# A change to a kernel

A Trainium2 kernel in Tile for eight cores. Each change is traced through the code before it is run; then its result is given, and at the end why.

## The inputs

From the reference program:

~~~python
kernel_name = 'mk_vit_tower_d1_tok_img1024_r4_37e685'
~~~

The reference program's inputs, by name, type and shape, before any split over the cores:

~~~text
x: bfloat16 [64, 3, 96, 96]
L0_tok_W: bfloat16 [256, 768]
L0_tok_b: bfloat16 [256]
L0_tok_cls_token: bfloat16 [1, 1, 256]
L0_tok_pos_enc: bfloat16 [1, 37, 256]
L0_attn_time_mix_k: bfloat16 [256]
L0_attn_time_mix_v: bfloat16 [256]
L0_attn_time_mix_r: bfloat16 [256]
L0_attn_time_decay: bfloat16 [256]
L0_attn_time_first: bfloat16 [256]
L0_attn_Wk: bfloat16 [256, 256]
L0_attn_Wv: bfloat16 [256, 256]
L0_attn_Wr: bfloat16 [256, 256]
L0_attn_Wo: bfloat16 [256, 256]
L0_attn_ln_w: bfloat16 [256]
L0_attn_ln_b: bfloat16 [256]
L0_ffn_w_gate: bfloat16 [704, 256]
L0_ffn_w_up: bfloat16 [704, 256]
L0_ffn_w_down: bfloat16 [256, 704]
~~~

## The kernel

This version passes the check below. Lines that stand in the diff are not repeated here, as marked.

~~~python
import ml_dtypes
import numpy as np
from concourse import mybir
from concourse.masks import make_identity
BF = mybir.dt.bfloat16
F16 = mybir.dt.float16
F32R = mybir.dt.float32r
F32 = mybir.dt.float32
I32 = mybir.dt.int32
I16 = mybir.dt.int16
ALU = mybir.AluOpType
ACTF = mybir.ActivationFunctionType
AX = mybir.AxisListType
NB = 8
T = 37
NT = NB * T
TP = T + 1
NP = NB * TP
D = 256
TILES = [(0, 128), (128, 128), (256, 40)]
CHUNKS = [(0, 128), (128, 128), (256, 96), (352, 128), (480, 128), (608, 96)]
EPS = 1e-5
NUDGE = 1.0 - 2.0**-22
def input_shard_spec():
    rows4 = ("core_b", "hbm")
    allc = ("core_a", "core_b", "hbm")
    return {
        "x": (allc, None, None, None),
        "L0_attn_Wk": (rows4, "core_a"),
        "L0_attn_Wv": (rows4, "core_a"),
        "L0_attn_Wr": (rows4, "core_a"),
        "L0_attn_Wo": (rows4, "core_a"),
        "L0_attn_time_mix_k": ("core_a",),
        "L0_attn_time_mix_v": ("core_a",),
        "L0_attn_time_mix_r": ("core_a",),
        "L0_ffn_w_gate": (rows4, "core_a"),
        "L0_ffn_w_up": (rows4, "core_a"),
        "L0_ffn_w_down": (allc, None),
    }
def kernel(tc, ins, outs):
    nc = tc.nc
    out = outs[0]
    groups = [list(range(8))]
    onehot_np = np.zeros((39, NT), np.float32)
    for b in range(NB):
        for t in range(T):
            onehot_np[t, b * T + t] = 1.0
            onehot_np[37 if t else 38, b * T + t] = 1.0
    onehot_d = nc.inline_tensor(onehot_np.astype(ml_dtypes.bfloat16), name="onehotc")
    def step(g, times=1):
        for _ in range(times):
            next(g, None)
    ET = mybir.EngineType
    with (
        tc.sbuf_pool(name="sb", bufs=1) as sb,
        tc.sbuf_pool(name="wk", bufs=3) as wk,
        tc.psum_pool(name="ps", bufs=1) as ps,
    ):
        mm = lambda name, shape=(128, 2, 512), dt=F32: ps.tile(list(shape), dt, name=name, tag="mm2", bufs=3)
        tp = lambda shape, name, dt=BF: ps.tile(shape, dt, name=name, tag="tp", bufs=2)
        bc = lambda ap, n: ap.unsqueeze(2).broadcast_to([ap.shape[0], ap.shape[1], n])
        w_sb = sb.tile([128, 2, 768], BF, name="w_sb")
        x_sb = sb.tile([96, 3, 768], BF, name="x_sb")
        aw = sb.tile([64, 4, 128], BF, name="aw")
        qw = sb.tile([128, 688], BF, name="qw")
        tmix = sb.tile([128, 3], BF, name="tmix")
        pv = sb.tile([128, 8], BF, name="pv")
        posb = sb.tile([39, D], BF, name="posb")
# ... lines 69 to 94 stand in the diff
            nc.gpsimd.dma_start(
                out=tmix[:, i : i + 1], in_=ins["L0_attn_time_mix_" + n][:].rearrange("(p o) -> p o", o=1)
            )
# ... lines 98 to 183 stand in the diff
        qx = sb.tile([128, 43, 16], F32, name="qx")
        qm = sb.tile([128, 43, 16], BF, name="qm")
        qt = sb.tile([128, 43, 16], F32, name="qt")
        wq = sb.tile([128, 512], F32, name="wq")
        wqd = sb.tile([128, 176], BF, name="wqd")
        wd2 = sb.tile([32, 4, 176], BF, name="wd2")
        qwv = qw.rearrange("p (b e) -> p b e", e=16)
        C32 = 2.0**22
        nc.vector.tensor_reduce(qmax[:], qwv, AX.X, ALU.max, apply_absolute_value=True)
        nc.vector.tensor_scalar(qsc[:], qmax[:], 1.0 / 6.0, 1e-12, ALU.mult, ALU.max)
# ... lines 194 to 269 stand in the diff
        for m in range(2):
            for i, dst in ((0, kps), (1, rps), (2, vps)):
                for j in range(2):
# ... lines 273 to 279 stand in the diff
                        )
            S = wk.tile([128, NP], F32, name="S")
            nc.vector.tensor_tensor_scan(S[:], decf[:, m, :], kps[:, m, 0:NP], 0.0, ALU.mult, ALU.add)
            G = wk.tile([128, NP], F32, name="G")
            nc.vector.scalar_tensor_tensor(G[:], S[:], first[:, m : m + 1], kps[:, m, 0:NP], ALU.mult, ALU.add)
            th = wk.tile([128, NP], F32, name="th")
            nc.scalar.activation(th[:], rps[:, m, 0:NP], ACTF.Tanh, scale=0.5)
            VR = wk.tile([128, NP], F32, name="VR")
            nc.vector.scalar_tensor_tensor(VR[:], th[:], 1.0, vps[:, m, 0:NP], ALU.add, ALU.mult)
# ... lines 289 to 315 stand in the diff
                remote_sem=cc.sems[1],
                repeat="R p f -> S p R f",
            )
            cc.wait_inc(cc.sems[0], inc, acquire=[frcv[:]])
# ... lines 320 to 355 stand in the diff
                bm[0:n], hc[0:n].rearrange("p k i j -> p k j i"), AX.X, ALU.max, apply_absolute_value=True
            )
            yield
            sc = wk.tile([128, 2, 8], F32, name="sc")
            iv = wk.tile([128, 2, 8], F32, name="iv")
            nc.vector.tensor_scalar(sc[0:n], bm[0:n], r6[0:n, 0:1], 1e-12, ALU.mult, ALU.max)
            yield
            nc.vector.reciprocal(iv[0:n], sc[0:n])
            yield
            nc.vector.tensor_scalar(iv[0:n], iv[0:n], r6[0:n, 1:2], None, ALU.mult)
            yield
            bci = lambda a: a.unsqueeze(2).broadcast_to([n, 2, 16, 8])
            xn = wk.tile([128, 2, 16, 8], F32, name="xn")
            M = wk.tile([128, 2, 16, 8], BF, name="M")
            eng.tensor_tensor(xn[0:n], hc[0:n], bci(iv[0:n]), ALU.mult)
            nc.scalar.activation(M[0:n], xn[0:n], ACTF.Abs, scale=C32)
            yield
            nc.vector.tensor_scalar(M[0:n], M[0:n], 1.5 * C32, None, ALU.max)
            yield
            eng.tensor_tensor(xn[0:n], xn[0:n], M[0:n], ALU.add)
            yield
            eng.tensor_tensor(xn[0:n], xn[0:n], M[0:n], ALU.subtract)
            yield
            xq = wk.tile([128, 2, 16, 8], F32, name="xq")
            eng.tensor_tensor(xq[0:n], xn[0:n], bci(sc[0:n]), ALU.mult)
            xqp = tp([128, 2, 128], "xqp", F32)
            for k in range(2):
                nc.tensor.transpose(xqp[:, k, 0:n], xq[0:n, k].rearrange("p i j -> p (i j)"), ident32[0:n, 0:n])
            if i < 2:
                xqT = sb.tile([128, 2, 128], F32R, name="xqT_%d" % i)
                nc.scalar.copy(xqT[:, :, 0:n], xqp[:, :, 0:n])
                xqTs[i] = xqT
# ... lines 388 to 393 stand in the diff
                n = TILES[i][1]
                for w, dst in ((0, gps), (176, ups)):
                    for s in range(2):
                        for k in range(2):
                            nc.tensor.matmul(
                                dst[0:n, s, 0:352],
                                xqTs[i][:, k, 0:n],
                                frcv_v[:, 2 * s : 2 * s + 2, k, w : w + 176],
                                start=(k == 0),
                                stop=(k == 1),
                            )
                return gps[0:n, :, 0:352], ups[0:n, :, 0:352]
            gu = mm("gu2")
            for a, w in ((0, 0), (1, 176)):
                for s in range(2):
                    for k in range(2):
                        nc.tensor.matmul(
                            gu[0:104, a, 0:352],
                            xqz[:, k, 64 - 64 * s : 168 - 64 * s],
                            frcv_v[:, 2 * s : 2 * s + 2, k, w : w + 176],
                            start=(s == 0 and k == 0),
                            stop=(s == 1 and k == 1),
                        )
            return gu[0:104, 0:1, 0:352], gu[0:104, 1:2, 0:352]
        ocs = [sb.tile([128, 256], BF, name="oc%d" % i) for i in range(3)]
        orcvs = [sb.tile([128, 8, 256], BF, name="orcv%d" % i) for i in range(3)]
        def ffn(i):
            t0, n = TILES[i]
            H = 2 if i < 2 else 1
            p = n if i < 2 else 104
            B = 2 * H
            gv, uv = gate_up(i)
            sg = sb.tile([128, H, 352], F32, name="sg%d" % i)
            nc.scalar.activation(sg[0:p], gv, ACTF.Silu)
            yield
            hh = sb.tile([128, B, 16, 11], F32, name="hh%d" % i)
            nc.vector.tensor_tensor(hh[0:p].rearrange("p (a c) i j -> p a (c i j)", a=H), sg[0:p], uv, ALU.mult)
            yield
            bm = sb.tile([128, B, 11], F32, name="hbm%d" % i)
            nc.vector.tensor_reduce(
                bm[0:p], hh[0:p].rearrange("p a i j -> p a j i"), AX.X, ALU.max, apply_absolute_value=True
            )
            yield
            sc = sb.tile([128, B, 11], F32, name="hsc%d" % i)
            iv = sb.tile([128, B, 11], F32, name="hiv%d" % i)
            scb = sb.tile([128, B, 11], BF, name="hscb%d" % i)
            nc.vector.tensor_scalar(sc[0:p], bm[0:p], 1.0 / 6.0, 1e-12, ALU.mult, ALU.max)
            yield
            nc.vector.reciprocal(iv[0:p], sc[0:p])
            nc.gpsimd.tensor_copy(scb[0:p], sc[0:p])
            yield
            bci = lambda a: a.unsqueeze(2).broadcast_to([p, B, 16, 11])
            xn = sb.tile([128, B, 16, 11], F16, name="hxn%d" % i)
            M = sb.tile([128, B, 16, 11], BF, name="hM%d" % i)
            if i < 2:
                bx = lambda a, b: iv[0:p, a:b].unsqueeze(2).broadcast_to([p, b - a, 16, 11])
                nc.gpsimd.tensor_tensor(xn[0:p, 3:4], hh[0:p, 3:4], bx(3, 4), ALU.mult)
                nc.vector.tensor_tensor(xn[0:p, 0:3], hh[0:p, 0:3], bx(0, 3), ALU.mult)
            else:
                nc.gpsimd.tensor_tensor(xn[0:p], hh[0:p], bci(iv[0:p]), ALU.mult)
            nc.scalar.activation(M[0:p], xn[0:p], ACTF.Abs, scale=512.0)
            yield
            nc.vector.tensor_scalar(M[0:p], M[0:p], 768.0, None, ALU.max)
            yield
            nc.vector.tensor_tensor(xn[0:p], xn[0:p], M[0:p], ALU.add)
            yield
            nc.vector.tensor_tensor(xn[0:p], xn[0:p], M[0:p], ALU.subtract)
            yield
            hq = hqs[i]
            hqv = hq[0:p, 0 : B * 176].rearrange("p (a i j) -> p a i j", a=B, i=16)
            nc.vector.tensor_tensor(hqv, xn[0:p], bci(scb[0:p]), ALU.mult)
            C = 3 * H
            hqp = tp([128, C, 128], "hqp%d" % i)
            for ch in range(C):
                o = CHUNKS[ch][0]
                nc.tensor.transpose(hqp[:, ch, 0:p], hq[0:p, o : o + 128], ident[0:p, 0:p])
# ... lines 470 to 498 stand in the diff
            replica_groups=groups, shared_outs=[orcvs[i][0 : TILES[i][1]] for i in range(3)], sems=3
        ) as cc:
            incs = []
            for i, (t0, n) in enumerate(TILES):
                incs.append(
                    cc.remote_dma_broadcast_einops(
                        orcvs[i][0:n], ocs[i][0:n], remote_sem=cc.sems[i], repeat="R p f -> S p R f"
                    )
                )
            for i, (t0, n) in enumerate(TILES):
                cc.wait_inc(cc.sems[i], incs[i], acquire=[orcvs[i][0:n]])
        man.__exit__(None, None, None)
        of = out.rearrange("b t d -> (b t) d").rearrange("(r n) d -> n r d", r=8)
        for i, (t0, n) in enumerate(TILES):
            (nc.sync, nc.scalar, nc.sync)[i].dma_start(out=of[t0 : t0 + n], in_=orcvs[i][0:n])
~~~

## The check

Each version is built for the chip and then run in the instruction-level simulator with its race detector on. The run must end, and the outputs must be finite and agree with the reference within bounds. A version can fail by a data race, a semaphore race, a deadlock, NaN or inf, wrong values, a read of memory that it has not written, or a refusal by the build. The simulator fills memory that was never written with NaN and refuses most reads of bytes that still belong to an earlier tile. Tile gives a tile its slot at its first write; tiles of one tag take their slots in the order in which the code first writes them, while other ready work may be reordered; a deadlock over slots is found when the kernel is built. The race detector takes semaphore waits and drains, with what follows from them, as order. Queue order serves between TensorE's matmuls and transposes, except in the row-tile case below; on another engine it does not order a compute instruction's write after an earlier compute instruction's read, whatever the distance. It also counts as data races, when nothing orders them, two engines on one PSUM bank and 32-partition quadrant, reads included; two matmuls from different row tiles of one tiling mode into one bank and quadrant; and two Pool instructions in which different Q7 cores both read or both write the same 16 partitions, the cores being counted from each operand's start partition. A wait on an engine's compute instruction covers its earlier compute instructions. Most reads of SBUF or PSUM bytes last written under another tensor's name are refused, padding included.

## Change 1, to the kernel above

~~~diff
--- before.py
+++ after.py
@@ -69,26 +69,28 @@
         onehot = sb.tile([39, NT], BF, name="onehot")
         ident = sb.tile([128, 128], BF, name="ident")
         ident32 = sb.tile([128, 128], F32, name="ident32")
+        wmop = sb.tile([128, 512], BF, name="wmop")
+        man = tc.manual_schedule(engines={ET.PE, ET.Activation, ET.DVE, ET.Pool, ET.SP})
+        man.__enter__()
         nc.vector.memset(qw[64:128, 0:512], 0.0)
+        nc.vector.memset(wmop[:], 0.0)
         xv = ins["x"].rearrange("b c (g q) w -> c g b (q w)", q=8)
-        nc.scalar.dma_start(
-            out=w_sb[:], in_=ins["L0_tok_W"][:, :].rearrange("(h p) f -> p h f", p=128)
-        )
+        wv = ins["L0_tok_W"][:, :].rearrange("(h p) f -> h p f", p=128)
+        for i, n in enumerate(("gate", "up")):
+            nc.scalar.dma_start(
+                out=qw[0:88, 256 * i : 256 * i + 256].rearrange("p (g c) -> p g c", g=2),
+                in_=ins["L0_ffn_w_" + n][:, :].rearrange("(g p) c -> p g c", g=2),
+            )
+        nc.scalar.dma_start(out=w_sb[:, 0, :], in_=wv[0])
         for c in range(3):
             nc.sync.dma_start(out=x_sb[:, c, :], in_=xv[c])
+        nc.sync.dma_start(out=w_sb[:, 1, :], in_=wv[1])
         for i, n in enumerate(("Wk", "Wr", "Wv", "Wo")):
             nc.sync.dma_start(out=aw[:, i, :], in_=ins["L0_attn_" + n][:, :])
         nc.sync.dma_start(out=onehot[:], in_=onehot_d[:, :])
-        for i, n in enumerate(("gate", "up")):
-            nc.sync.dma_start(
-                out=qw[0:88, 256 * i : 256 * i + 256].rearrange("p (g c) -> p g c", g=2),
-                in_=ins["L0_ffn_w_" + n][:, :].rearrange("(g p) c -> p g c", g=2),
-            )
-        nc.sync.dma_start(
+        nc.gpsimd.dma_start(
             out=qw[:, 512:688], in_=ins["L0_ffn_w_down"][:, :].rearrange("r (P f) -> P r f", P=4)
         )
-        man = tc.manual_schedule(engines={ET.PE, ET.Activation, ET.DVE, ET.Pool})
-        man.__enter__()
         make_identity(nc, ident32[:])
         nc.gpsimd.tensor_copy(ident[:], ident32[:])
         for i, n in enumerate("krv"):
@@ -98,86 +100,23 @@
         nc.gpsimd.dma_start(out=posb[0:37, :], in_=ins["L0_tok_pos_enc"][0])
         nc.gpsimd.dma_start(out=posb[37:38, :], in_=ins["L0_tok_b"][:].rearrange("(o d) -> o d", o=1))
         nc.gpsimd.dma_start(out=posb[38:39, :], in_=ins["L0_tok_cls_token"][0])
-        for i, n in enumerate(("ln_w", "ln_b", "time_decay", "time_first")):
-            nc.gpsimd.dma_start(
-                out=pv[:, 2 * i : 2 * i + 2], in_=ins["L0_attn_" + n][:].rearrange("(k p) -> p k", p=128)
-            )
         xT = sb.tile([128, 6, NT], BF, name="xT")
         xTv = xT.rearrange("p f (b t) -> p f b t", t=T)
         xtT = sb.tile([128, 2, NP + 2], F32R, name="xtT")
         zero = sb.tile([128, NP], F32, name="zero")
         mhalf = sb.tile([128, 2], F32, name="mhalf")
-        r6c = sb.tile([128, 2], F32, name="r6c")
         xqz = sb.tile([128, 2, 168], F32R, name="xqz")
         dsnd = sb.tile([128, 6, 32], BF, name="dsnd")
         nc.vector.memset(xTv[:, :, :, 0:1], 0.0)
         xtv = xtT[:, :, 0:NP].rearrange("p k (b t) -> p k b t", t=TP)
         nc.vector.memset(xtv[:, :, :, 0:1].bitcast(F32), 0.0)
         nc.vector.memset(xtT[:, :, NP : NP + 2].bitcast(F32), 0.0)
-        nc.gpsimd.memset(zero[:], 0.0)
-        nc.gpsimd.memset(mhalf[:], -0.5)
-        nc.gpsimd.memset(r6c[:, 0:1], 1.0 / 6.0)
-        nc.gpsimd.memset(r6c[:, 1:2], -NUDGE)
-        wT = sb.tile([128, 6, 256], BF, name="wT")
-        asnd = sb.tile([128, 448], F32R, name="asnd")
-        arcv = sb.tile([128, 7, 8, 64], F32R, name="arcv")
-        mixs = sb.tile([128, 2, 3], F32, name="mixs")
-        xcs = []
-        for c in range(3):
-            xc = wk.tile([96, 6, 128], BF, name="xc")
-            nc.vector.tensor_copy(
-                xc.rearrange("p n (q e) -> p n q e", e=16),
-                x_sb[:, c, :].rearrange("p (q n e) -> p n q e", q=8, e=16),
-            )
-            xcs.append(xc)
-        def xpart(c):
-            xtp = tp([128, 6, 96], "xtp")
-            for nw in range(6):
-                nc.tensor.transpose(xtp[:, nw, :], xcs[c][:, nw, :], ident[0:96, 0:96])
-            src = xtp.rearrange("p w (n h b) -> p h b n w", h=2, b=8)
-            for h in range(2):
-                dst = xTv[:, 2 * c + h, :, 1:].rearrange("p b (n w) -> p b n w", w=6)
-                (nc.vector.tensor_copy if h == 0 else nc.scalar.copy)(dst, src[:, h])
-        def wpart(hf):
-            wtp = mm("wtp", (128, 2, 1024), BF)
-            for f in range(6):
-                nc.tensor.transpose(
-                    wtp[:, 0, f * 128 : f * 128 + 128], w_sb[:, hf, f * 128 : f * 128 + 128], ident[:]
-                )
-            (nc.scalar.copy if hf == 0 else nc.vector.tensor_copy)(
-                wT[:, :, hf * 128 : hf * 128 + 128], wtp[:, 0, 0:768].rearrange("p (f d) -> p f d", f=6)
-            )
-        xpart(0)
-        wpart(0)
-        wpart(1)
-        xpart(1)
-        xpart(2)
-        apt = tp([128, 4, 64], "apt")
-        for i in range(4):
-            nc.tensor.transpose(apt[:, i, :], aw[:, i, :], ident[0:64, 0:64])
-        nc.vector.tensor_copy(mixs[:, 0, :], tmix[:])
-        nc.vector.tensor_scalar(mixs[:, 1, :], tmix[:], -1.0, 1.0, ALU.mult, ALU.add)
-        for i in range(3):
-            for j in range(2):
-                nc.vector.tensor_scalar(
-                    asnd[:, (2 * i + j) * 64 : (2 * i + j + 1) * 64],
-                    apt[:, i, :],
-                    mixs[:, j, i : i + 1],
-                    None,
-                    ALU.mult,
-                )
-        nc.vector.tensor_scalar(asnd[:, 384:448], apt[:, 3, :], 0.5, None, ALU.mult)
-        with tc.collective(replica_groups=groups, shared_outs=[arcv[:]], sems=1) as cc:
-            inc = cc.remote_dma_broadcast_einops(
-                arcv[:],
-                asnd.rearrange("p (j f) -> p j f", j=7),
-                remote_sem=cc.sems[0],
-                repeat="R p j f -> S p j R f",
-            )
-            cc.wait_inc(cc.sems[0], inc, acquire=[arcv[:]])
-        arcv_v = arcv.rearrange("p j (k P) f -> p j k (P f)", k=2)
-        nc.gpsimd.memset(xqz[:].bitcast(F32), 0.0)
-        nc.gpsimd.memset(dsnd[96:128], 0.0)
+        nc.vector.memset(mhalf[:], -0.5)
+        nc.vector.memset(zero[:], 0.0)
+        def warm(k):
+            wt = mm("warm")
+            for _ in range(k):
+                nc.tensor.matmul(wt[:, 0, :], wmop[:, 0:128], wmop[:], start=True, stop=True)
         qmax = sb.tile([128, 43], F32, name="qmax")
         qsc = sb.tile([128, 43], F32, name="qsc")
         qinv = sb.tile([128, 43], F32, name="qinv")
@@ -194,76 +133,160 @@
         nc.vector.reciprocal(qinv[:], qsc[:])
         nc.vector.tensor_scalar(qinv[:], qinv[:], NUDGE, None, ALU.mult)
         nc.gpsimd.tensor_tensor(qx[:], qwv, bc(qinv[:], 16), ALU.mult)
+        for i, n in enumerate(("ln_w", "ln_b", "time_decay", "time_first")):
+            nc.gpsimd.dma_start(
+                out=pv[:, 2 * i : 2 * i + 2], in_=ins["L0_attn_" + n][:].rearrange("(k p) -> p k", p=128)
+            )
+        wT = sb.tile([128, 6, 256], BF, name="wT")
+        asnd = sb.tile([128, 7, 64], F32R, name="asnd")
+        arcvs = [sb.tile([128, j, 8, 64], F32R, name="arcv%d" % i) for i, j in enumerate((2, 2, 3))]
+        mixs = sb.tile([128, 2, 3], F32, name="mixs")
+        xcs = []
+        def xcopy(c):
+            xc = wk.tile([96, 6, 128], BF, name="xc")
+            nc.vector.tensor_copy(
+                xc.rearrange("p n (q e) -> p n q e", e=16),
+                x_sb[:, c, :].rearrange("p (q n e) -> p n q e", q=8, e=16),
+            )
+            xcs.append(xc)
+        def xpart(c):
+            xtp = tp([128, 6, 96], "xtp")
+            for nw in range(6):
+                nc.tensor.transpose(xtp[:, nw, :], xcs[c][:, nw, :], ident[0:96, 0:96])
+            src = xtp.rearrange("p w (n h b) -> p h b n w", h=2, b=8)
+            for h in range(2):
+                dst = xTv[:, 2 * c + h, :, 1:].rearrange("p b (n w) -> p b n w", w=6)
+                (nc.vector.tensor_copy if h == 0 else nc.scalar.copy)(dst, src[:, h])
+        def wpart(hf):
+            wtp = mm("wtp", (128, 2, 1024), BF)
+            for f in range(6):
+                nc.tensor.transpose(
+                    wtp[:, 0, f * 128 : f * 128 + 128], w_sb[:, hf, f * 128 : f * 128 + 128], ident[:]
+                )
+            nc.scalar.copy(
+                wT[:, :, hf * 128 : hf * 128 + 128], wtp[:, 0, 0:768].rearrange("p (f d) -> p f d", f=6)
+            )
+        warm(8)
+        xcopy(0)
+        xpart(0)
+        wpart(0)
+        xcopy(1)
+        xcopy(2)
+        xpart(1)
+        xpart(2)
+        wpart(1)
+        nc.scalar.activation(qm[:], qx[:], ACTF.Abs, scale=C32)
+        apt = tp([128, 4, 64], "apt")
+        for i in range(4):
+            nc.tensor.transpose(apt[:, i, :], aw[:, i, :], ident[0:64, 0:64])
+        nc.vector.tensor_copy(mixs[:, 0, :], tmix[:])
+        nc.vector.tensor_scalar(mixs[:, 1, :], tmix[:], -1.0, 1.0, ALU.mult, ALU.add)
+        for i in range(3):
+            for j in range(2):
+                if i < 2:
+                    nc.vector.tensor_scalar(asnd[:, 2 * i + j], apt[:, i, :], mixs[:, j, i : i + 1], None, ALU.mult)
+                else:
+                    nc.scalar.activation(asnd[:, 2 * i + j], apt[:, i, :], ACTF.Copy, scale=mixs[:, j, i : i + 1])
+        nc.scalar.activation(asnd[:, 6], apt[:, 3, :], ACTF.Copy, scale=0.5)
+        nc.vector.tensor_scalar(qm[:], qm[:], 1.5 * C32, None, ALU.max)
+        with tc.collective(replica_groups=groups, shared_outs=[a[:] for a in arcvs], sems=3) as cc:
+            incs = []
+            for g, (lo, hi) in enumerate(((0, 2), (2, 4), (4, 7))):
+                incs.append(
+                    cc.remote_dma_broadcast_einops(
+                        arcvs[g][:], asnd[:, lo:hi], remote_sem=cc.sems[g], repeat="R p j f -> S p j R f"
+                    )
+                )
+            for g in range(3):
+                cc.wait_inc(cc.sems[g], incs[g], acquire=[arcvs[g][:]])
+        arv = [a[:, j].rearrange("p (k P) f -> p k (P f)", k=2) for a in arcvs for j in range(a.shape[1])]
+        G_, D_ = (0, 32), (32, 43)
+        def round_fp4(lo, hi):
+            nc.gpsimd.tensor_tensor(qt[:, lo:hi], qx[:, lo:hi], qm[:, lo:hi], ALU.add)
+            nc.gpsimd.tensor_tensor(qx[:, lo:hi], qt[:, lo:hi], qm[:, lo:hi], ALU.subtract)
+        round_fp4(*G_)
         pvf = sb.tile([128, 6], F32, name="pvf")
+        first = sb.tile([128, 2], F32, name="first")
+        silu1 = sb.tile([128, 1], F32, name="silu1")
+        dec = sb.tile([128, 2], F32, name="dec")
+        dec2 = sb.tile([128, 2], F32, name="dec2")
+        decf = sb.tile([128, 2, NP], F32, name="decf")
         nc.scalar.copy(pvf[:], pv[:, 0:6])
-        first = sb.tile([128, 2], F32, name="first")
         nc.scalar.activation(first[:], pv[:, 6:8], ACTF.Exp)
-        silu1 = sb.tile([128, 1], F32, name="silu1")
         nc.scalar.activation(silu1[:], zero[:, 0:1], ACTF.Silu)
-        dec = sb.tile([128, 2], F32, name="dec")
         nc.scalar.activation(dec[:], pvf[:, 4:6], ACTF.Tanh, scale=0.5)
-        dec2 = sb.tile([128, 2], F32, name="dec2")
         nc.scalar.activation(dec2[:], dec[:], ACTF.Copy, scale=0.5, bias=0.5)
-        nc.scalar.activation(qm[:], qx[:], ACTF.Abs, scale=C32)
-        decf = sb.tile([128, 2, NP], F32, name="decf")
         for k in range(2):
             nc.scalar.activation(decf[:, k, :], zero[:], ACTF.Identity, bias=dec2[:, k : k + 1])
-        nc.gpsimd.memset(decf.rearrange("p k (b t) -> p k b t", t=TP)[:, :, :, 0:1], 0.0)
         hs, ha = [], []
         hpa, hpb = mm("hpa"), mm("hpb")
         for i, (t0, n) in enumerate(TILES):
             hs.append((hpa, hpa, hpb)[i][0:n, i % 2, 0:256])
-            nc.tensor.matmul(hs[i], onehot[:, t0 : t0 + n], posb[:], start=True, stop=False)
-        for fs in ((0,), (1,), (2,), (3, 4, 5)):
+        for fs in ((0,), (1,), (2,), (3, 4, 5, 6)):
             for i, (t0, n) in enumerate(TILES):
                 for f in fs:
-                    nc.tensor.matmul(hs[i], xT[:, f, t0 : t0 + n], wT[:, f, :], start=False, stop=(f == 5))
-        mvs, rrs, xhs = [], [], []
-        for i, (t0, n) in enumerate(TILES):
-            st = wk.tile([128, 6], F32, name="st")
-            mv = wk.tile([128, 2], F32, name="mv")
-            nc.vector.bn_stats(st[0:n], hs[i])
-            nc.vector.bn_aggr(mv[0:n], st[0:n])
-            ve = wk.tile([128, 2], F32, name="ve")
+                    if f < 6:
+                        nc.tensor.matmul(hs[i], xT[:, f, t0 : t0 + n], wT[:, f, :], start=(f == 0), stop=False)
+                    else:
+                        nc.tensor.matmul(hs[i], onehot[:, t0 : t0 + n], posb[:], start=False, stop=True)
+        warm(6)
+        sts = [wk.tile([128, 6], F32, name="st") for _ in range(3)]
+        mvs = [wk.tile([128, 2], F32, name="mv") for _ in range(3)]
+        ves = [wk.tile([128, 2], F32, name="ve") for _ in range(3)]
+        rrs = [wk.tile([128, 2], F32, name="rr") for _ in range(3)]
+        def stat(i):
+            nc.vector.bn_stats(sts[i][0 : TILES[i][1]], hs[i])
+        def aggr(i):
+            n = TILES[i][1]
+            mv, ve, rr = mvs[i], ves[i], rrs[i]
+            nc.vector.bn_aggr(mv[0:n], sts[i][0:n])
             nc.vector.tensor_scalar(ve[0:n, 1:2], mv[0:n, 1:2], 1.0 + EPS, EPS * EPS, ALU.mult, ALU.add)
-            nc.vector.tensor_scalar(ve[0:n, 0:1], mv[0:n, 1:2], EPS, None, ALU.add)
-            rr = wk.tile([128, 2], F32, name="rr")
-            nc.gpsimd.tensor_tensor(rr[0:n], ve[0:n], mhalf[0:n], ALU.pow)
-            mvs.append(mv)
-            rrs.append(rr)
+            nc.gpsimd.tensor_tensor(rr[0:n, 1:2], ve[0:n, 1:2], mhalf[0:n, 1:2], ALU.pow)
+        stat(0)
+        stat(1)
+        aggr(0)
+        stat(2)
+        aggr(1)
+        aggr(2)
         xps = [tp([128, NT], "xps", F32) for _ in range(2)]
         for i, (t0, n) in enumerate(TILES):
             xh = wk.tile([128, 256], F32, name="xh")
             nc.vector.tensor_scalar(xh[0:n], hs[i], mvs[i][0:n, 0:1], rrs[i][0:n, 1:2], ALU.subtract, ALU.mult)
             for k in range(2):
                 nc.tensor.transpose(xps[k][:, t0 : t0 + n], xh[0:n, k * 128 : k * 128 + 128], ident32[0:n, 0:n])
+            if i < 2:
+                warm(1)
         xpv = [a.rearrange("p (b t) -> p b t", t=T) for a in xps]
         nc.scalar.activation(xtv[:, 1, :, 1:], xpv[1], ACTF.Identity, bias=pvf[:, 3:4], scale=pvf[:, 1:2])
         nc.vector.tensor_scalar(xtv[:, 0, :, 1:], xpv[0], pvf[:, 0:1], pvf[:, 2:3], ALU.mult, ALU.add)
-        for i, (t0, n) in enumerate(TILES):
-            s1 = wk.tile([128, 2], F32, name="s1")
-            nc.gpsimd.tensor_scalar(s1[0:n, 0:1], rrs[i][0:n, 0:1], 1.0, None, ALU.add)
-            nc.gpsimd.tensor_scalar(s1[0:n, 1:2], mvs[i][0:n, 0:1], rrs[i][0:n, 0:1], -1.0, ALU.mult, ALU.mult)
-            hat = wk.tile([128, 256], F32, name="hat")
-            nc.scalar.activation(hat[0:n], hs[i], ACTF.Identity, bias=s1[0:n, 1:2], scale=s1[0:n, 0:1])
-            ha.append(hat)
-        nc.vector.tensor_scalar(qm[:], qm[:], 1.5 * C32, None, ALU.max)
-        for lo, hi in ((32, 43), (0, 32)):
-            nc.gpsimd.tensor_tensor(qt[:, lo:hi], qx[:, lo:hi], qm[:, lo:hi], ALU.add)
-            nc.gpsimd.tensor_tensor(qx[:, lo:hi], qt[:, lo:hi], qm[:, lo:hi], ALU.subtract)
-            if lo == 0:
-                break
-            nc.gpsimd.tensor_tensor(
-                wqd.rearrange("p (i j) -> p j i", i=16), qx[:, 32:43, :], bc(qsc[:, 32:43], 16), ALU.mult
-            )
-            for P in range(4):
-                nc.sync.dma_start(out=wd2[:, P, :], in_=wqd[32 * P : 32 * P + 32, :])
+        nc.gpsimd.memset(decf.rearrange("p k (b t) -> p k b t", t=TP)[:, :, :, 0:1], 0.0)
         nc.gpsimd.tensor_tensor(
             wq.rearrange("p (g i j) -> p g j i", g=4, i=16),
             qx[:, 0:32, :].rearrange("p (g j) i -> p g j i", g=4),
             qsc[:, 0:32].rearrange("p (g j) -> p g j", g=4).unsqueeze(3).broadcast_to([128, 4, 8, 16]),
             ALU.mult,
         )
+        for i, (t0, n) in enumerate(TILES):
+            s1 = wk.tile([128, 2], F32, name="s1")
+            nc.gpsimd.tensor_scalar(ves[i][0:n, 0:1], mvs[i][0:n, 1:2], EPS, None, ALU.add)
+            nc.gpsimd.tensor_tensor(rrs[i][0:n, 0:1], ves[i][0:n, 0:1], mhalf[0:n, 0:1], ALU.pow)
+            nc.gpsimd.tensor_scalar(s1[0:n, 0:1], rrs[i][0:n, 0:1], 1.0, None, ALU.add)
+            nc.gpsimd.tensor_scalar(s1[0:n, 1:2], mvs[i][0:n, 0:1], rrs[i][0:n, 0:1], -1.0, ALU.mult, ALU.mult)
+            hat = wk.tile([128, 256], F32, name="hat")
+            nc.scalar.activation(hat[0:n], hs[i], ACTF.Identity, bias=s1[0:n, 1:2], scale=s1[0:n, 0:1])
+            ha.append(hat)
+        fsnd = sb.tile([128, 352], F32R, name="fsnd")
+        frcv = sb.tile([128, 8, 352], F32R, name="frcv")
+        drcv = sb.tile([128, 8, 6, 32], BF, name="drcv")
+        def gather_gate_up():
+            fpt = tp([128, 4, 88], "fpt", F32)
+            for g in range(4):
+                nc.tensor.transpose(fpt[:, g, :], wq[0:88, g * 128 : g * 128 + 128], ident32[0:88, 0:88])
+            for g in range(2):
+                nc.scalar.copy(
+                    fsnd[:, g * 176 : g * 176 + 176].rearrange("p (i j) -> p j i", i=16),
+                    fpt[:, 2 * g : 2 * g + 2, :].rearrange("p a b -> p (a b)").rearrange("p (j i) -> p j i", i=16),
+                )
         kps, vps, rps = mm("kps"), mm("vps"), mm("rps")
         zT = sb.tile([128, 2, NT], F32R, name="zT")
         v37 = lambda a: a.rearrange("p (b t) -> p b t", t=TP)[:, :, 0:T]
@@ -273,7 +296,7 @@
                     for k in range(2):
                         nc.tensor.matmul(
                             dst[:, m, 0:NP],
-                            arcv_v[:, 2 * i + j, k, 128 * m : 128 * m + 128],
+                            arv[2 * i + j][:, k, 128 * m : 128 * m + 128],
                             xtT[:, k, 1 - j : 1 - j + NP],
                             start=(j == 0 and k == 0),
                             stop=(j == 1 and k == 1),
@@ -289,27 +312,40 @@
             (nc.gpsimd if m == 0 else nc.vector).tensor_tensor(
                 zT[:, m, :].rearrange("p (b t) -> p b t", t=T), v37(G), v37(VR), ALU.mult
             )
-        fsnd = sb.tile([128, 352], F32R, name="fsnd")
-        frcv = sb.tile([128, 8, 352], F32R, name="frcv")
-        drcv = sb.tile([128, 8, 6, 32], BF, name="drcv")
-        fpt = tp([128, 4, 88], "fpt", F32)
-        for g in range(4):
-            nc.tensor.transpose(fpt[:, g, :], wq[0:88, g * 128 : g * 128 + 128], ident32[0:88, 0:88])
-        for g in range(2):
-            nc.scalar.copy(
-                fsnd[:, g * 176 : g * 176 + 176].rearrange("p (i j) -> p j i", i=16),
-                fpt[:, 2 * g : 2 * g + 2, :].rearrange("p a b -> p (a b)").rearrange("p (j i) -> p j i", i=16),
-            )
-        dpt = tp([128, 6, 32], "dpt")
-        wd2f = wd2.rearrange("p a b -> p (a b)")
-        for ch in range(6):
-            o, n = CHUNKS[ch]
-            nc.tensor.transpose(dpt[0:n, ch, :], wd2f[:, o : o + n], ident[0:32, 0:32])
-        nc.scalar.copy(dsnd[0:96], dpt[0:96])
-        for s in range(2):
-            nc.scalar.copy(dsnd[96:128, 3 * s : 3 * s + 2], dpt[96:128, 3 * s : 3 * s + 2])
+        gather_gate_up()
         with tc.collective(replica_groups=groups, shared_outs=[frcv[:], drcv[:]], sems=2) as cc:
             inc = cc.remote_dma_broadcast_einops(frcv[:], fsnd[:], remote_sem=cc.sems[0], repeat="R p f -> S p R f")
+            round_fp4(*D_)
+            nc.gpsimd.tensor_tensor(
+                wqd.rearrange("p (i j) -> p j i", i=16), qx[:, 32:43, :], bc(qsc[:, 32:43], 16), ALU.mult
+            )
+            for P in range(4):
+                nc.sync.dma_start(out=wd2[:, P, :], in_=wqd[32 * P : 32 * P + 32, :])
+            wd2f = wd2.rearrange("p a b -> p (a b)")
+            nc.gpsimd.memset(dsnd[96:128], 0.0)
+            def down_shard():
+                dpt = tp([128, 6, 32], "dpt")
+                for ch in range(6):
+                    o, n = CHUNKS[ch]
+                    nc.tensor.transpose(dpt[0:n, ch, :], wd2f[:, o : o + n], ident[0:32, 0:32])
+                nc.scalar.copy(dsnd[0:96], dpt[0:96])
+                for s in range(2):
+                    nc.scalar.copy(dsnd[96:128, 3 * s : 3 * s + 2], dpt[96:128, 3 * s : 3 * s + 2])
+            hqs = [sb.tile([128, 736 if i < 2 else 384], BF, name="hq%d" % i) for i in range(3)]
+            nc.gpsimd.memset(xqz[:].bitcast(F32), 0.0)
+            for i in range(3):
+                nc.gpsimd.memset(hqs[i][:, 704 if i < 2 else 352 :], 0.0)
+            ypss = []
+            for i, (t0, n) in enumerate(TILES):
+                yps = mm("yps")
+                y = yps[0:n, 0, 0:256]
+                nc.tensor.matmul(y, ident32[0:n, 0:n], ha[i][0:n], start=True, stop=False)
+                for k in range(2):
+                    nc.tensor.matmul(y, zT[:, k, t0 : t0 + n], arv[6][:, k, :], start=False, stop=(k == 1))
+                ypss.append(y)
+            warm(8)
+            down_shard()
+            warm(6)
             inc2 = cc.remote_dma_broadcast_einops(
                 drcv.rearrange("p r a b -> p r (a b)"),
                 dsnd.rearrange("p a b -> p (a b)"),
@@ -320,36 +356,28 @@
             cc.wait_inc(cc.sems[1], inc2, acquire=[drcv[:]])
         frcv_v = frcv.rearrange("p (k P) f -> p P k f", k=2)
         h2s, xqTs = [None] * 3, [None] * 3
+        r6c = sb.tile([128, 2], F32, name="r6c")
+        nc.gpsimd.memset(r6c[:, 0:1], 1.0 / 6.0)
+        nc.gpsimd.memset(r6c[:, 1:2], -NUDGE)
         def ln2(i):
             t0, n = TILES[i]
             eng = nc.gpsimd if i == 2 else nc.vector
-            yps = mm("yps")
-            y = yps[0:n, 0, 0:256]
-            for k in range(2):
-                nc.tensor.matmul(y, zT[:, k, t0 : t0 + n], arcv_v[:, 6, k, :], start=(k == 0), stop=(k == 1))
-            h2 = sb.tile([128, 256], F32, name="h2_%d" % i)
-            h2s[i] = h2
-            nc.vector.tensor_tensor(h2[0:n], y, ha[i][0:n], ALU.add)
-            yield
+            y = ypss[i]
             st = wk.tile([128, 6], F32, name="st2")
             mv = wk.tile([128, 2], F32, name="mv2")
-            nc.vector.bn_stats(st[0:n], h2[0:n])
+            nc.vector.bn_stats(st[0:n], y)
             yield
             nc.vector.bn_aggr(mv[0:n], st[0:n])
+            hc = wk.tile([128, 2, 16, 8], F32, name="hc")
+            nc.scalar.activation(
+                hc[0:n], y.rearrange("p (k j i) -> p k i j", k=2, i=16), ACTF.Identity, bias=mv[0:n, 0:1], scale=-1.0
+            )
             ve = wk.tile([128, 1], F32, name="ve2")
             rr = wk.tile([128, 1], F32, name="rr2")
             nc.vector.tensor_scalar(ve[0:n], mv[0:n, 1:2], EPS, None, ALU.add)
             nc.gpsimd.tensor_tensor(rr[0:n], ve[0:n], mhalf[0:n, 0:1], ALU.pow)
             r6 = wk.tile([128, 2], F32, name="r6")
             nc.gpsimd.tensor_tensor(r6[0:n], rr[0:n].broadcast_to([n, 2]), r6c[0:n], ALU.mult)
-            hc = wk.tile([128, 2, 16, 8], F32, name="hc")
-            nc.scalar.activation(
-                hc[0:n],
-                h2[0:n].rearrange("p (k j i) -> p k i j", k=2, i=16),
-                ACTF.Identity,
-                bias=mv[0:n, 0:1],
-                scale=-1.0,
-            )
             yield
             bm = wk.tile([128, 2, 8], F32, name="bm")
             nc.vector.tensor_reduce(
@@ -388,6 +416,10 @@
             else:
                 nc.scalar.copy(xqz[:, :, 64 : 64 + n], xqp[:, :, 0:n])
             yield
+        def keep_h2(i):
+            n = TILES[i][1]
+            h2s[i] = sb.tile([128, 256], F32, name="h2_%d" % i)
+            nc.scalar.copy(h2s[i][0:n], ypss[i])
         def gate_up(i):
             if i < 2:
                 gps, ups = mm("gps"), mm("ups")
@@ -470,29 +502,30 @@
             hqT = sb.tile([128, C, 128], BF, name="hqT%d" % i)
             (nc.scalar.copy if i < 2 else nc.vector.tensor_copy)(hqT[:, :, 0:p], hqp[:, :, 0:p])
             d = tp([128, 256], "dps%d" % i, F32)
+            nc.tensor.matmul(d[0:n], ident32[0:n, 0:n], h2s[i][0:n], start=True, stop=False)
             for ch in range(6):
                 K = CHUNKS[ch][1]
                 lhs = hqT[0:K, ch, 0:n] if i < 2 else hqT[0:K, ch % 3, 64 * (ch // 3) : 64 * (ch // 3) + n]
-                nc.tensor.matmul(d[0:n], lhs, drcv[0:K, :, ch, :], start=(ch == 0), stop=(ch == 5))
-            yield
-            nc.vector.tensor_tensor(ocs[i][0:n], h2s[i][0:n], d[0:n], ALU.add)
-            yield
-        hqs = [sb.tile([128, 736 if i < 2 else 384], BF, name="hq%d" % i) for i in range(3)]
-        for i in range(3):
-            nc.gpsimd.memset(hqs[i][:, 704 if i < 2 else 352 :], 0.0)
+                nc.tensor.matmul(d[0:n], lhs, drcv[0:K, :, ch, :], start=False, stop=(ch == 5))
+            yield
+            (nc.scalar.copy if i < 2 else nc.vector.tensor_copy)(ocs[i][0:n], d[0:n])
+            yield
         L = [ln2(i) for i in range(3)]
         F = [ffn(i) for i in range(3)]
         A0, A1, A2 = L
+        KEEP = [15, 17, 19]
         B0, B1, B2 = F
         order = [
-            A0, A0, A1, A0, A1, A2, A1, A2, A2,
+            A0, A1, A0, A2, A1, A2,
             A0, A0, A1, A0, A1, A0, A1, A0, A1, A2, A1, A0, A0, A2, A0, A2, A0, A2,
             A2, B0, A1, A1, A2, A1, A1, B1, A2, A2, A2,
-            B0, B0, B0, B1, B0, B0, B1, B0, B0, B1, B0, B1, B0, B1, B2, B2, B2, B1, B1, B2, B1, B2, B1,
+            B0, B0, B0, B1, B0, B0, B2, B1, B0, B0, B1, B0, B1, B0, B1, B2, B2, B1, B1, B2, B1, B2, B1,
             B2, B0, B2, B2, B2, B2, B1, B2,
         ]
-        for g in order:
+        for k, g in enumerate(order):
             step(g)
+            if k in KEEP:
+                keep_h2(KEEP.index(k))
         for g in L + F:
             assert next(g, None) is None
         with tc.collective(
~~~

### Trace

1. Hunks in order.
 - Hunk 1: `manual_schedule` opens earlier and adds SP. New `wmop` [128,512] BF. Gate/up loads and half of `w_sb` move to the scalar queue, and the down load goes to gpsimd.
 - Hunk 2: memsets move to DVE. `warm(k)` takes a fresh `mm` tile (tag `mm2`, bufs=3) and writes it k times.
 - Hunk 3: the x/W path moves after the quantiser start. `asnd` becomes [128,7,64] and `arcv` splits into three tiles with three semaphores. `hs` drops its onehot-first matmul for a last one. `sts/mvs/ves/rrs` are taken up front, and `gather_gate_up` is a function.
 - Hunk 4: `arv[...]` replaces `arcv_v`.
 - Hunk 5: the second collective now encloses the D rounding, `down_shard`, `hqs`, three `yps` matmul groups (tag `mm2`), `warm(8)` and `warm(6)`.
 - Hunk 6: `ln2` reads `ypss[i]` in PSUM. `keep_h2` copies it to SBUF.
 - Hunk 7: `h2` enters `dps` through an identity matmul. The order list gets `KEEP`.

2. Loads. `qw[64:128,0:512]` is zeroed by DVE, then rows 0:88 are written by DMA. Rows 64:88 overlap, and Tile derives the write-after-write wait from the access history. `w_sb[:,0,:]` and `w_sb[:,1,:]` are read by `wpart(0)` and `wpart(1)` after their own DMAs. `wmop` is zeroed on all 512 columns before `warm(8)`, so it is never read unwritten.

3. PSUM budget. An `mm` tile of 2×512 fp32 is 4096 bytes, or two banks. Three slots are six banks, and two one-bank `tp` slots make eight. `warm` writes `wt[:,0,:]`, 512 fp32, which is exactly one bank. The operands are BF in SBUF, legal for TensorE.

4. `mm2` slots, first part. `warm(8)` takes s0, `wtp(0)` s1, `wtp(1)` s2. `hpa` then takes s0 and `hpb` s1. `warm(6)` takes s2 after the `wtp(1)` copy on ACT. The two `warm(1)` calls need a slot while `hpa` and `hpb` are live; each gets s2, since the previous `wt` has only PE writers. Does this block? No: no reader exists for a `wt`, so it is released when its matmuls end.

5. `kps`, `rps`, `vps`. First-write order is kps, rps, vps. kps takes s2. rps needs `hpa`, freed by `hat` 0 and 1, and vps needs `hpb`, freed by `hat` 2. These ACT instructions wait on `s1` from Pool, which waits on `rrs`, `ves` and the `wq` product. None needs a later PE instruction, so this handover is sound. `th` on ACT comes after the hats in code order, and PE has its slots by then.

6. `hs` groups. `hpa` row 0 and row 1 are separate banks and `hpb` row 0 is another. `start=(f == 0)` opens each bank once, and f=6 closes with `onehot`/`posb`. No group clears another's bits.

7. Attention collective. `arcvs` have j = 2, 2, 3, and sources `asnd[:, 0:2]`, `2:4`, `4:7` match. `arv` therefore has 7 entries: 0..5 for Wk, Wr, Wv pairs and 6 for Wo. `dst` uses index `2*i+j`, at most 5, so the indexing agrees. Each group has its own semaphore.

8. `mm2` slots, second part. Both m passes read `kps`, `rps`, `vps`, and after m=1 all three are free. The loop `for i, (t0, n) in enumerate(TILES): yps = mm("yps")` first-writes three tiles, which take all three slots. Who reads them? Only `nc.vector.bn_stats(st[0:n], y)`, the ACT `hc` activation, and `nc.scalar.copy(h2s[i][0:n], ypss[i])` in `keep_h2`. All are issued by the `order` loop after the collective block.

9. Next on PE stands `warm(8)`, which calls `wt = mm("warm")`: a fourth `mm2` tile while yps0, yps1 and yps2 are all live. Its first matmul needs one yps released. Could yps0 be released without later code? Its last reader is `keep_h2(0)`, run when k reaches `KEEP[0]` = 15. So the matmul waits for an ACT copy.

10. Can that ACT copy run? ACT is under `manual_schedule` with `ET.Activation`, so its issue order is the code's. Before step k=0 of the order loop, ACT has `nc.scalar.copy(dsnd[0:96], dpt[0:96])` from `down_shard()`, plus two further copies. These read `dpt`, written by `nc.tensor.transpose(dpt[0:n, ch, :], ...)`. Those transposes stand on PE after `warm(8)`, and PE is also in the manual set.

11. The ring: `warm(8)` matmul → release of a yps → `keep_h2` (and `hc`) on ACT → earlier ACT copy of `dpt` → `dpt` transposes on PE → `warm(8)` on PE. Might a different yps break it? yps1 waits for k=17 and yps2 for k=19, both later on the same ACT queue. Might the warm tile be first-written earlier than the yps tiles? Tiles of one tag are first written in code order, and PE order is fixed, so no.

12. Could the earlier slots leave one spare? The tag has `bufs=3`, and the eight banks are used up (step 3). `mm` is the only route for `warm`, `yps`, `kps` and the others, so there is none. A second `warm(6)` after `down_shard()` would ask again.

13. Remaining places. `KEEP`: order index 15 is the sixteenth entry, A2; each generator in `L` has by then taken its `hc` step (indices 0–5). `B0`, which needs `gps` and `ups`, first appears at index 25, after all three keeps, so that later part is balanced. In `dps`, `ident32` with `h2s` opens the group and the six chunks use `start=False`; `h2s[i]` is written first. `xqz` and the `hqs` tails are zeroed before their readers. PSUM reads by `bn_stats` have a single PSUM input, which is legal.

14. Weighing. The transfers, shapes and accumulation flags close. The slot ring of steps 8–11 is certain on every schedule permitted by the manual engines, and it is met when slots are assigned, before any simulated value exists. The forecast is a deadlock over the `mm2` slots found at build: three live `yps` tiles and a `warm` tile with three slots.

Verdict before the run: it deadlocks (chance of passing: 4 in 100).

### Result

The version deadlocked.

~~~text
concourse.bass_interp.DeadlockException: Deadlock detected!
Tile warm_458 (needed by I-459, InstMatmult from kernel.py::119) is waiting for a slot of tag 'mm2' of pool 'ps' (bufs=3); all of that tag's slots are held by yps_446, yps_450, yps_454.
If the tiles on a line above must be live at the same time, raise bufs= for their tag or give some of them another tag.
Core 0, ins I-460, InstMatmult from kernel.py::119 deadlocked waiting for instruction I-459, InstMatmult from kernel.py::119 to start in instruction I-460
Core 0, ins I-461, InstMatmult from kernel.py::119 deadlocked waiting for instruction I-460, InstMatmult from kernel.py::119 to start in instruction I-461
Core 0, ins I-468, InstMatmult from kernel.py::330 deadlocked waiting for instruction I-466, InstMatmult from kernel.py::119 to start in instruction I-468
Core 0, ins I-469, InstMatmult from kernel.py::330 deadlocked waiting for instruction I-468, InstMatmult from kernel.py::330 to start in instruction I-469
Core 0, ins I-470, InstMatmult from kernel.py::330 deadlocked waiting for instruction I-468, InstMatmult from kernels/tile_own_4
~~~

## Trying a fix

Steps 8 to 11 found it: `warm_458` is `warm(8)`'s fourth `mm2` tile, needed by I-459, while `yps_446`, `yps_450` and `yps_454` hold `bufs=3`. Step 12's `warm(6)` repeats it. Both need bytes outside a new slot; the last `yps` has an unused second bank.

~~~diff
--- before.py
+++ after.py
@@ -114,8 +114,9 @@
         nc.vector.memset(mhalf[:], -0.5)
         nc.vector.memset(zero[:], 0.0)
-        def warm(k):
-            wt = mm("warm")
+        def warm(k, dst=None):
+            if dst is None:
+                dst = mm("warm")[:, 0, :]
             for _ in range(k):
-                nc.tensor.matmul(wt[:, 0, :], wmop[:, 0:128], wmop[:], start=True, stop=True)
+                nc.tensor.matmul(dst, wmop[:, 0:128], wmop[:], start=True, stop=True)
         qmax = sb.tile([128, 43], F32, name="qmax")
         qsc = sb.tile([128, 43], F32, name="qsc")
@@ -344,7 +345,7 @@
                     nc.tensor.matmul(y, zT[:, k, t0 : t0 + n], arv[6][:, k, :], start=False, stop=(k == 1))
                 ypss.append(y)
-            warm(8)
+            warm(8, yps[:, 1, :])
             down_shard()
-            warm(6)
+            warm(6, yps[:, 1, :])
             inc2 = cc.remote_dma_broadcast_einops(
                 drcv.rearrange("p r a b -> p r (a b)"),
~~~

The 14 warm matmuls in the collective ask for no slot, so the `dpt` transposes can follow. Each writes 512 fp32, exactly bank 1 of the last `yps`, while `y` lies in bank 0; `start=True` clears no bit of `y`. The kept copies free all three slots before `gps` and `ups`. The generator steps recount to 11 each. What remains is a fault in the large reordering that the build stop hid. Chance of passing: 76 in 100.

The patched version passed the check.

The run confirms that taking no `mm2` slot for these two warm calls cures the fault, and it showed no further fault; the patched version was not run on a chip. All 14 warm matmuls stay, and so do the three early `yps` groups. What the patch gives up is the warm calls' own tile: they now write into the last `yps` tile, which its own readers keep live past them in any case. The section before the patch is wrong to say that `warm(6)` repeats the fault and that both calls need bytes outside a new slot. `warm(8)` closes a ring because the ACT copies of `dpt` stand before `keep_h2(0)`, and the transposes that they read stand behind `warm(8)`. `warm(6)` also asks for a fourth tile, but it stands behind those transposes. By the printed code nothing that ACT runs up to `keep_h2(0)` needs PE work behind `warm(6)`, so its first matmul would wait for that copy and then go on. A version with only `warm(8)` mended was not run. The other warm calls needed no mending.

## Why change 1 failed

A tile keeps its slot until its last access has run, and in-order engines let nothing overtake a first write that waits for a slot. The rule comes from the code's `bufs=3`, the message and the manual schedule of PE and ACT. Before the change, `ln2` took each `yps` itself and its only reader, the add into `h2`, stood before the next `yield`; no warm tile asked for a slot in between.

On a chip. The build stops while the instructions are being ordered, so no program exists and nothing reaches a chip.

The trace in hindsight. The forecast was right. Steps 8 to 11 decided it, and the run of the patched version bears them out: with no slot asked for by the two calls, the ring is gone.

Step 1 has slips, and the verdict rests on none of them. It says that half of `w_sb` moves to the scalar queue; all of `w_sb` was loaded there before, and its second half moves to `nc.sync`. Its "memsets move to DVE" holds for `zero` and `mhalf` only; those of `r6c`, `xqz` and `dsnd` stay on `nc.gpsimd`. Its hunk labels slip too: the diff prints eight hunks, with `keep_h2` in the seventh, and the `dps` matmul with the order list in the eighth.

Recounted and correct in step 13: `KEEP[0]` at index 15 is A2, and B0 first stands at index 25, after the keeps at 15, 17 and 19. The slot names s0 to s2 in steps 4 and 5 are a guess, and the verdict does not rest on them.

To carry over. When a change adds a tile to a tag, count the tiles of that tag still live there. Then, if they hold all the slots, check that the last accesses of at least one of them do not stand, through data or through a fixed engine order, behind work that the new tile itself holds up. Asking for a tile beyond `bufs` is no deadlock in itself: without such a ring the first write only waits.
